# A change to a kernel

A Trainium2 kernel in raw Bass. Each change is traced through the code before it is run; then its result is given, and at the end why.

## The kernel

This version passes the check below. Parts that the changes do not touch are left out, as marked.

~~~python
from contextlib import ExitStack
import concourse.bass as bass
from concourse import mybir
F32 = mybir.dt.float32
F32R = mybir.dt.float32r
ALU = mybir.AluOpType
ACT = mybir.ActivationFunctionType
AX = mybir.AxisListType
P = 128
KB = 1024
EPS = 1e-5
EPS_FFN = 1e-12
def perceiver_block(nc, a, out):
    B, T, D = a["x"].shape
    S = a["ctxT"].shape[0] // B * a["ctxT"].shape[3]
    H = 16
    DH = D // H
    KT = D // P
    HPG = P // DH
    G = H // HPG
    CH = a["ctxT"].shape[3]
    C = S // CH
    JT = CH // P
    NKT = S // P
    TOK = B * T
    E = a["W_router"].shape[2]
    I = a["W1"].shape[2]
    IT = I // P
    IC = I // CH
    NW1 = E * KT
    SCALE = float(DH) ** -0.5
    NH2 = B * H
    TPH = T // H
    G2 = NH2 // HPG
    assert G == JT and T == P and TPH * H == P and KT == G and IC * B == 8
    with ExitStack() as ctx:
        base = -(-nc.sbuf_base // 32) * 32
        ctx.enter_context(nc.sbuf_tensor("arena", [P, (207 * KB) // 4], F32))
        def at(name, shape, dtype, kb):
            return nc.alloc_sbuf_tensor_at(name, shape, dtype, offset=base + int(kb * KB))
        def sem(name):
            return ctx.enter_context(nc.semaphore(name))
# ... lines 43 to 48 left out
        ctxH = [at(f"ctxH{c}", [P, KT, CH], F32R, 32 + 8 * c) for c in range(C)]
        ctxL = [at(f"ctxL{c}", [P, KT, CH], F32R, 64 + 8 * c) for c in range(C)]
        raw = [at(f"raw{c}", [P, KT, CH], F32, 64 + 8 * c) for c in range(C)]
        V = at("V", [P, NKT, D], F32, 96)
        Pm = at("Pm", [P, HPG, S], F32, 128)
        PT = at("PT", [P, 2, HPG, JT, T], F32, 160)
        Kr = at("Kr", [P, C, CH], F32, 176)
        x = at("x_sb", [P, B, D], F32, 192)
        qT = at("qT", [P, G, TOK], F32, 196)
        attnT = at("attnT", [P, G, TOK], F32, 200)
        ident = at("ident", [P, P], F32, 204)
        RT = at("RT", [P, T], F32, 204.5)
        rexp = at("rexp", [P, HPG, DH], F32, 205)
# ... lines 62 to 86 left out
        KM = at("KM", [P, G2, HPG, P], F32, 136)
# ... lines 88 to 104 left out
        def cols(n):
            col[0] += n
            assert col[0] <= 384
            return small[:, col[0] - n:col[0]]
        NLN = 5 * B
# ... lines 110 to 115 left out
        bias3 = cols(3 * G).rearrange("p (k g) -> p k g", k=3)
        mx = cols(2 * HPG * C).rearrange("p (k h c) -> p k h c", k=2, h=HPG)
        den = cols(B * H).rearrange("p (n h) -> p n h", h=HPG)
        recip = cols(HPG)
# ... lines 120 to 127 left out
        ps = ctx.enter_context(nc.psum_tensor("ps", [P, 8, CH], F32))
        T_BANKS = (4, 5)
        K_BANK, PV_BANK = 6, 7
        QKV_BANKS = (4, 5, 6, 7, 0, 1)
        QK2_BANKS = (2, 0)
        CT_BANKS = (2, 0)
        NP = B * G
        NOT_YET = 3.0e38
        x_in, wq_in, wk_in, wv_in, bias_in = (sem(n) for n in ("x_in", "wq_in", "wk_in", "wv_in", "bias_in"))
        raw_in = [sem(f"raw_in{c}") for c in range(C)]
# ... lines 138 to 144 left out
        ctx_hi, ctx_split, ctx_hi1, ctx_split1 = sem("ctx_hi"), sem("ctx_split"), sem("ctx_hi1"), sem("ctx_split1")
        k_mm, k_done = sem("k_mm"), sem("k_done")
        v_mm, v_act, v_dve = sem("v_mm"), sem("v_act"), sem("v_dve")
        s_mm, s_done = sem("s_mm"), sem("s_done")
        exp_done, t_mm = sem("exp_done"), sem("t_mm")
        pt_act, pt_dve = sem("pt_act"), sem("pt_dve")
        pv_mm, rexp_done, r_mm, r_copied, o_done = (
            sem(n) for n in ("pv_mm", "rexp_done", "r_mm", "r_copied", "o_done"))
        dve_step = sem("dve_step")
# ... lines 154 to 166 left out
        qkv_dram = nc.dram_tensor("qkv_dram", [B, 3, T, D], F32, kind="Internal").ap()
        c_dram = nc.dram_tensor("c_dram", [B, T, D], F32, kind="Internal").ap()
# ... lines 169 to 173 left out
        def _(sp):
            sp.dma_start(wk_raw[:], a["xWk"]).then_inc(wk_in, 16)
            sp.dma_start(raw[0][:], a["ctxT"][0]).then_inc(raw_in[0], 16)
            sp.dma_start(bias3, a["bias3"]).then_inc(bias_in, 16)
            sp.dma_start(wv_raw[:], a["xWv"]).then_inc(wv_in, 16)
            sp.dma_start(x[:], a["x"].rearrange("b t d -> t b d")).then_inc(x_in, 16)
            sp.dma_start(wq[:], a["xWq"]).then_inc(wq_in, 16)
            for c in range(1, C):
                sp.dma_start(raw[c][:], a["ctxT"][c]).then_inc(raw_in[c], 16)
            for c in range(C):
                sp.wait_ge(k_mm, C * (G - 1) + c + 1)
                sp.dma_start(raw[c][:], a["ctxT"][C + c]).then_inc(raw_in[c], 16)
            sp.wait_ge(v_mm, B * C * JT)
            sp.dma_start(wo[:], a["xWo"]).then_inc(wo_in, 16)
            sp.dma_start(wq2[:], a["wq"]).then_inc(wqkv2_in, 16)
            sp.wait_ge(k_mm, NP * C)
            sp.dma_start(wk2[:], a["wk"]).then_inc(wqkv2_in, 16)
            sp.dma_start(wv2[:], a["wv"]).then_inc(wqkv2_in, 16)
            sp.dma_start(wo2[:], a["wo"]).then_inc(wo2_in, 16)
            w1_v = a["W1"].rearrange("e (k p) i -> (e k) p i", p=P)
            for n in range(2):
                sp.dma_start(w1raw[n][:], w1_v[n]).then_inc(w1_in[n], 16)
            sp.wait_ge(s_mm, NP * C * HPG)
            for n in range(2):
                sp.dma_start(rowsA[:, n, :], a["rows"][n:n + 1, :].to_broadcast([P, D])).then_inc(rowsA_in, 16)
            sp.dma_start(wr[:], a["W_router"]).then_inc(wr_in, 16)
            sp.wait_ge(pv_mm, NP * C)
            for n in range(8):
                sp.dma_start(rows[:, n, :], a["rows"][2 + n:3 + n, :].to_broadcast([P, D])).then_inc(rows_in, 16)
            for b in range(B):
                sp.wait_ge(qkv_ready, 3 * (b + 1))
                sp.dma_start(qkv_by_token[b], qkvn[:, b, :, :]).then_inc(qkv_out[b], 16)
                sp.wait_ge(qkv_out[b], 16)
                sp.dma_start(qkvp[:, b, :, :, :], qkv_by_position[b]).then_inc(qkv_in[b], 16)
            sp.dma_start(b1raw[:], a["b1"]).then_inc(b1_in, 16)
            for b in range(B):
                sp.wait_ge(c2_ready, b + 1)
                sp.dma_start(c_by_position[b], c2[b][:]).then_inc(c2_out[b], 16)
                sp.wait_ge(c2_out[b], 16)
                sp.dma_start(cn[:, b, :], c_dram[b]).then_inc(c2_in[b], 16)
            for n in range(2, NW1):
                sp.wait_ge(w1_split, n - 1)
                sp.dma_start(w1raw[n % 2][:], w1_v[n]).then_inc(w1_in[n % 2], 16)
                if n == 3:
                    sp.wait_ge(o2_mm, B)
                    sp.wait_ge(b1_split, 2)
                    sp.dma_start(woF[:], a["ffn_Wo"]).then_inc(woF_in, 16)
            for b in range(B):
                sp.wait_ge(out_ready, b + 1)
                sp.dma_start(out[b], u[:, b, :]).then_inc(stored, 16)
            sp.wait_ge(stored, 16 * B)
        @block.gpsimd
        def _(pool):
            pool.memset(ident[:], 0.0).then_inc(ident_done, 1)
            pool.memset(minus_half, -0.5).then_inc(half_done, 1)
            for e in range(E):
                pool.memset(order[:, e:e + 1], float(E - e)).then_inc(half_done, 1)
            pool.wait_ge(ident_done, 1)
            pool.affine_select(out=ident[:], in_=ident[:], compare_op=ALU.not_equal, fill=1.0, base=0,
                               pattern=[[-1, P]], channel_multiplier=1).then_inc(ident_done, 1)
            def rsqrt(n):
                pool.wait_ge(half_done, 1 + E)
                pool.wait_ge(var_done, n + 1)
                pool.tensor_tensor(rstd[:, n:n + 1], vareps[:, n:n + 1], minus_half, ALU.pow).then_inc(rstd_done, 1)
            for b in range(B):
                rsqrt(b)
            pool.wait_ge(v_mm, C * JT)
            for c in range(C):
                pool.wait_ge(raw_in[c], 32)
                pool.tensor_copy(ctxH[c][:], raw[c][:]).then_inc(ctx_hi1, 1)
                pool.wait_ge(ctx_hi1, c + 1)
                pool.tensor_tensor(ctxL[c][:], raw[c][:], ctxH[c][:].bitcast(F32), ALU.subtract).then_inc(ctx_split1, 1)
            pool.wait_ge(pv_mm, NP * C)
            pool.memset(KM[:], 0.0).then_inc(km_zero, 1)
            pool.wait_ge(km_zero, 1)
            for n in range(B, NLN):
                rsqrt(n)
        @block.scalar
        def _(act):
            act.wait_ge(wv_in, 16)
            act.copy(wvH[:], wv_raw[:]).then_inc(wv_hi, 1)
            def values(b, c, j):
                n = (b * C + c) * JT + j
                act.wait_ge(v_mm, n + 1)
                if b:
                    act.wait_ge(pv_mm, G * C)
                act.copy(V[:, c * JT + j, :], ps[:, T_BANKS[j % 2], :]).then_inc(v_act, 1)
            def exponentials(p, i):
                act.wait_ge(s_done, (p * C + C - 1) * HPG + i + 1)
                act.activation(Pm[:, i, :], Pm[:, i, :], ACT.Exp, bias=mx[:, p % 2, i, C - 1:C], scale=-1.0,
                               accum_out=den[:, p, i:i + 1]).then_inc(exp_done, 1)
            def probs_T(p, c, i):
                act.wait_ge(t_mm, (p * C + c) * HPG + i + 1)
                if p * C + c >= 2:
                    act.wait_ge(pv_mm, p * C + c - 1)
                act.copy(PT[:, c % 2, i, :, :].rearrange("p k t -> p (k t)"),
                         ps[:, T_BANKS[i % 2], :]).then_inc(pt_act, 1)
            def reciprocals_T(p):
                act.wait_ge(r_mm, p + 1)
                if p:
                    act.wait_ge(o_done, 2 * p)
                act.copy(RT[:], ps[:, PV_BANK, P:2 * P]).then_inc(r_copied, 1)
# ... lines 276 to 282 left out
            for m in range(G):
                act.wait_ge(q_mm, m + 1)
                act.activation(qT[:, m, :], ps[:, (m + 2) % 4, 0:TOK], ACT.Identity, bias=bqs[:, m:m + 1],
                               scale=SCALE).then_inc(q_done, 1)
            for c in range(1, C):
                for j in (0, 2):
                    values(0, c, j)
            for p in range(1, NP + 1):
                late = p >= 2 and p != G + 1
                if p == G + 1:
                    n = [(c, j) for c in range(C) for j in (0, 2)]
                    for i in range(HPG):
                        exponentials(p - 1, i)
                        values(1, *n[i])
                    for c, j in n[HPG:]:
                        values(1, c, j)
                else:
                    exponentials(p - 1, 0)
                    exponentials(p - 1, 1)
                    if late:
                        reciprocals_T(p - 2)
                    exponentials(p - 1, 2)
                probs_T(p - 1, 0, 0)
                probs_T(p - 1, 0, 1)
                if p != G + 1:
                    exponentials(p - 1, 3)
                probs_T(p - 1, 0, 2)
                for c in range(1, C):
                    for i in range(3):
                        probs_T(p - 1, c, i)
                if p == G:
                    reciprocals_T(p - 1)
            reciprocals_T(NP - 1)
            def transposed(dst, sem_in, b, bank, sem_out):
                act.wait_ge(sem_in, b + 1)
                act.copy(dst[:, :, b * T:(b + 1) * T],
                         ps[:, bank, :].rearrange("p (k t) -> p k t", k=KT)).then_inc(sem_out, 1)
# ... lines 320 to 357 left out
        def _(dve):
            steps = [0]
            def step(ins):
                steps[0] += 1
                ins.then_inc(dve_step, 1)
                dve.wait_ge(dve_step, steps[0])
# ... lines 364 to 371 left out
            def split(c):
                dve.wait_ge(raw_in[c], 16)
                dve.tensor_copy(ctxH[c][:], raw[c][:]).then_inc(ctx_hi, 1)
                dve.wait_ge(ctx_hi, c + 1)
                dve.tensor_tensor(ctxL[c][:], raw[c][:], ctxH[c][:].bitcast(F32), ALU.subtract).then_inc(ctx_split, 1)
            def keys(p, c):
                n = p * C + c
                dve.wait_ge(k_mm, n + 1)
                if p:
                    dve.wait_ge(s_mm, (n - C + 1) * HPG)
                dve.tensor_scalar(Kr[:, c, :], ps[:, K_BANK, :], bias3[:, 1, p % G:p % G + 1], None,
                                  ALU.add).then_inc(k_done, 1)
            def values(b, c, j):
                n = (b * C + c) * JT + j
                dve.wait_ge(v_mm, n + 1)
                if b:
                    dve.wait_ge(pv_mm, G * C)
                dve.tensor_copy(V[:, c * JT + j, :], ps[:, T_BANKS[j % 2], :]).then_inc(v_dve, 1)
            def negative_scores(p, c):
                for i in range(HPG):
                    n = (p * C + c) * HPG + i
                    dve.wait_ge(s_mm, n + 1)
                    if p:
                        dve.wait_ge(t_mm, n - C * HPG + 1)
                    if c:
                        dve.wait_ge(s_done, n - HPG + 1)
                    dve.tensor_scalar(Pm[:, i, c * CH:(c + 1) * CH], ps[:, i, :], -1.0,
                                      mx[:, p % 2, i, c - 1:c] if c else NOT_YET, ALU.mult, ALU.min,
                                      accum_out=mx[:, p % 2, i, c:c + 1]).then_inc(s_done, 1)
            def probs_T(p, c):
                dve.wait_ge(t_mm, (p * C + c) * HPG + HPG)
                if p * C + c >= 2:
                    dve.wait_ge(pv_mm, p * C + c - 1)
                dve.tensor_copy(PT[:, c % 2, HPG - 1, :, :].rearrange("p k t -> p (k t)"),
                                ps[:, T_BANKS[1], :]).then_inc(pt_dve, 1)
            def reciprocals(p):
                dve.wait_ge(exp_done, HPG * (p + 1))
                dve.reciprocal(recip, den[:, p, :]).then_inc(rexp_done, 1)
                dve.wait_ge(rexp_done, 2 * p + 1)
                if p:
                    dve.wait_ge(r_mm, p)
                dve.tensor_copy(rexp[:], recip.rearrange("p (h o) -> p h o", o=1).to_broadcast([P, HPG, DH]))\
                   .then_inc(rexp_done, 1)
            def outputs(p):
                b, g = divmod(p, G)
                dst = attnT[:, g, b * T:(b + 1) * T]
                dve.wait_ge(r_copied, p + 1)
                dve.wait_ge(pv_mm, C * (p + 1))
                dve.tensor_tensor(dst, ps[:, PV_BANK, 0:T], RT[:], ALU.mult).then_inc(o_done, 1)
                dve.wait_ge(o_done, 2 * p + 1)
                dve.tensor_scalar(dst, dst, bias3[:, 2, g:g + 1], None, ALU.add).then_inc(o_done, 1)
            dve.wait_ge(wk_in, 16)
            step(dve.tensor_copy(wkH[:], wk_raw[:]))
            dve.tensor_tensor(wkL[:], wk_raw[:], wkH[:].bitcast(F32), ALU.subtract).then_inc(wk_split, 1)
            split(0)
            dve.wait_ge(wv_hi, 1)
            dve.tensor_tensor(wvL[:], wv_raw[:], wvH[:].bitcast(F32), ALU.subtract).then_inc(wv_split, 1)
            dve.wait_ge(bias_in, 16)
            keys(0, 0)
            dve.tensor_scalar(bqs, bias3[:, 0, :], SCALE, None, ALU.mult).then_inc(bq_scaled, 1)
            dve.wait_ge(x_in, 16)
            for b in range(B):
                statistics(x[:, b, :], EPS, b)
# ... lines 435 to 439 left out
            negative_scores(0, 0)
            for c in range(1, C):
                keys(0, c)
                if c + 1 < C:
                    split(c + 1)
                for j in (1, 3):
                    values(0, c, j)
                negative_scores(0, c)
            for p in range(1, NP + 1):
                late = p >= 2 and p != G + 1
                if late:
                    reciprocals(p - 2)
                if p < NP:
                    keys(p, 0)
                    keys(p, 1)
                if late:
                    outputs(p - 2)
                if p < NP:
                    keys(p, 2)
                for c in range(C):
                    probs_T(p - 1, c)
                    if p < NP:
                        negative_scores(p, c)
                        if c == 1:
                            keys(p, 3)
                if p == G:
                    reciprocals(p - 1)
                    outputs(p - 1)
                    for c in range(C):
                        for j in (1, 3):
                            values(1, c, j)
            reciprocals(NP - 1)
# ... lines 472 to 475 left out
            for b in range(B):
# ... lines 477 to 599 left out
        def _(pe):
# ... lines 601 to 604 left out
            def product(dst, pairs):
                for n, (l, r) in enumerate(pairs):
                    mm = pe.matmul(dst, l, r, start=(n == 0), stop=(n == len(pairs) - 1))
                return mm
            def keys(p, c):
                b, g = divmod(p, G)
                if b:
                    pe.wait_ge(ctx_split1, c + 1)
                else:
                    pe.wait_ge(ctx_split, c + 1)
                if p * C + c:
                    pe.wait_ge(k_done, p * C + c)
                f = slice(g * P, (g + 1) * P)
                product(ps[:, K_BANK, :], [(w[:, k, f], t[:, k, :]) for k in range(KT)
                                           for w, t in ((wkH, ctxH[c]), (wkL, ctxH[c]), (wkH, ctxL[c]))]).then_inc(k_mm, 1)
            def values(b, c, j):
                n = (b * C + c) * JT + j
                if j % 2 == 0 and n > 1:
                    pe.wait_ge(v_act, n // 2)
                if j % 2 and n > 1:
                    pe.wait_ge(v_dve, n // 2)
                if b and c == 0 and j < 2:
                    pe.wait_ge(pt_act, 3 * C * G)
                    pe.wait_ge(pt_dve, C * G)
                t = slice(j * P, (j + 1) * P)
                product(ps[:, T_BANKS[j % 2], :], [(l[:, k, t], w[:, k, :]) for k in range(KT)
                                                   for l, w in ((ctxH[c], wvH), (ctxH[c], wvL), (ctxL[c], wvH))])\
                    .then_inc(v_mm, 1)
            def scores(p, c):
                n = p * C + c
                b, g = divmod(p, G)
                pe.wait_ge(k_done, n + 1)
                for i in range(HPG):
                    q = slice(DH * i, DH * (i + 1))
                    if n:
                        pe.wait_ge(s_done, (n - 1) * HPG + i + 1)
                    pe.matmul(ps[:, i, :], qT[q, g, b * T:(b + 1) * T], Kr[q, c, :], start=True, stop=True)\
                        .then_inc(s_mm, 1)
            def probs_T(p, c, i):
                pe.wait_ge(exp_done, HPG * p + i + 1)
                n = p * C + c
                if i == 0 and n:
                    pe.wait_ge(pt_act, 3 * n)
                if i == 1 and n:
                    pe.wait_ge(pt_dve, n)
                if i >= 2:
                    pe.wait_ge(pt_act, 3 * n + i - 1)
                for j in range(JT):
                    last = pe.transpose(ps[:, T_BANKS[i % 2], j * P:(j + 1) * P],
                                        Pm[:, i, c * CH + j * P:c * CH + (j + 1) * P], ident[:])
                last.then_inc(t_mm, 1)
            def weighted_values(p, c):
                n = p * C + c
                pe.wait_ge(pt_act, 3 * (n + 1))
                pe.wait_ge(pt_dve, n + 1)
                if c == 0 and p:
                    pe.wait_ge(o_done, 2 * p)
                g = p % G
                for j in range(JT):
                    for i in range(HPG):
                        q = slice(DH * i, DH * (i + 1))
                        last = pe.matmul(ps[q, PV_BANK, 0:T], V[:, c * JT + j, (HPG * g + i) * DH:(HPG * g + i + 1) * DH],
                                         PT[:, c % 2, i, j, :], start=(c == 0 and j == 0),
                                         stop=(c == C - 1 and j == JT - 1))
                last.then_inc(pv_mm, 1)
            def reciprocals_T(p):
                pe.wait_ge(rexp_done, 2 * (p + 1))
                pe.matmul(ps[:, PV_BANK, P:2 * P], rexp[:].rearrange("p h d -> p (h d)"), ident[:],
                          start=True, stop=True).then_inc(r_mm, 1)
            pe.wait_ge(wk_split, 1)
            keys(0, 0)
# ... lines 676 to 688 left out
            scores(0, 0)
            for c in range(1, C):
                keys(0, c)
                for j in range(JT):
                    values(0, c, j)
                scores(0, c)
            for p in range(1, NP + 1):
                more = p < NP
                late = p >= 2 and p != G + 1
                if more:
                    keys(p, 0)
                if late:
                    weighted_values(p - 2, C - 1)
                    reciprocals_T(p - 2)
                if more:
                    keys(p, 1)
                if p == 1 or p == G + 1:
                    pe.wait_ge(v_act, p // G * 2 * C + 2 * C)
                    pe.wait_ge(v_dve, p // G * 2 * C + 2 * C)
                for c in range(C):
                    probs_T(p - 1, c, 0)
                    probs_T(p - 1, c, 1)
                    if c == 0 and more:
                        keys(p, 2)
                    if c:
                        weighted_values(p - 1, c - 1)
                    probs_T(p - 1, c, 2)
                    probs_T(p - 1, c, 3)
                    if more:
                        scores(p, c)
                        if c == 1:
                            keys(p, 3)
                if p == G:
                    weighted_values(p - 1, C - 1)
                    reciprocals_T(p - 1)
                    for c in range(C):
                        for j in range(JT):
                            values(1, c, j)
            weighted_values(NP - 1, C - 1)
            reciprocals_T(NP - 1)
            pe.wait_ge(wo_in, 16)
            pe.wait_ge(o_done, 2 * NP)
            pe.wait_ge(s_done, NP * C * HPG)
# ... lines 732 to 851 left out
ROWS = ("L0_xattn_bo", "L0_attn_bq", "L0_attn_bk", "L0_attn_bv", "L0_attn_bo", "L0_attn_beta", "L0_attn_gamma",
        "L0_ffn_bo", "L0_ffn_ln_beta", "L0_ffn_ln_gamma")
def kernel(**inputs):
# ... lines 855 to 858 left out
    B, T, D = v["x"].shape
    CH = 512
# ... lines 861 to 876 left out
    for name, t in laid.items():
        t = np.ascontiguousarray(t)
        arrays["in_" + name] = t
        aps[name] = nc.dram_tensor("in_" + name, t.shape, mybir.dt.from_np(t.dtype), kind="ExternalInput").ap()
    out = nc.dram_tensor("out_dram", (B, T, D), F32, kind="ExternalOutput").ap()
# ... lines 882 to 885 left out
~~~

## The check

Each version is built for the chip and then run in the instruction-level simulator with its race detector on. The run must end, and the outputs must be finite and agree with the reference within bounds. A version can fail by a data race, a semaphore race, a deadlock, NaN or inf, wrong values, a read of memory that it has not written, or a refusal by the build. The simulator fills memory that was never written with NaN and refuses most reads of bytes that still belong to an earlier tile. The race detector takes semaphore waits and drains, with what follows from them, as order. Queue order serves between TensorE's matmuls and transposes, except in the row-tile case below; on another engine it does not order a compute instruction's write after an earlier compute instruction's read, whatever the distance. It also counts as data races, when nothing orders them, two engines on one PSUM bank and 32-partition quadrant, reads included; two matmuls from different row tiles of one tiling mode into one bank and quadrant; and two Pool instructions in which different Q7 cores both read or both write the same 16 partitions, the cores being counted from each operand's start partition. A wait on an engine's compute instruction covers its earlier compute instructions. Most reads of SBUF or PSUM bytes last written under another tensor's name are refused, padding included.

## Change 1, to the kernel above

~~~diff
--- before.py
+++ after.py
@@ -50,15 +50,19 @@
         ctxL = [at(f"ctxL{c}", [P, KT, CH], F32R, 64 + 8 * c) for c in range(C)]
         raw = [at(f"raw{c}", [P, KT, CH], F32, 64 + 8 * c) for c in range(C)]
         V = at("V", [P, NKT, D], F32, 96)
-        Pm = at("Pm", [P, HPG, S], F32, 128)
-        PT = at("PT", [P, 2, HPG, JT, T], F32, 160)
-        Kr = at("Kr", [P, C, CH], F32, 176)
+        NS = 7
+        Sm = [at(f"Sm{n}", [P, HPG, JT, T], F32, 128 + 8 * n) for n in range(NS)]
+        Kr = at("Kr", [P, 2, CH], F32, 184)
+        run = at("run", [P, HPG, T], F32, 188)
+        mb = at("mb", [P, HPG, T], F32, 190)
+        acc = at("acc", [P, HPG, T], F32, 192)
+        tmp = at("tmp", [P, HPG, T], F32, 194)
         x = at("x_sb", [P, B, D], F32, 192)
         qT = at("qT", [P, G, TOK], F32, 196)
         attnT = at("attnT", [P, G, TOK], F32, 200)
         ident = at("ident", [P, P], F32, 204)
         RT = at("RT", [P, T], F32, 204.5)
-        rexp = at("rexp", [P, HPG, DH], F32, 205)
+        ones = at("ones", [P, DH], F32, 205)
         small = at("small", [P, 384], F32, 205.5)
         wq = at("wq", [P, KT, D], F32, 160)
         xn = at("xn", [P, B, D], F32, 168)
@@ -114,9 +118,7 @@
         minus_half = cols(1)
         bqs = cols(G)
         bias3 = cols(3 * G).rearrange("p (k g) -> p k g", k=3)
-        mx = cols(2 * HPG * C).rearrange("p (k h c) -> p k h c", k=2, h=HPG)
-        den = cols(B * H).rearrange("p (n h) -> p n h", h=HPG)
-        recip = cols(HPG)
+        mq = cols(HPG)
         mx2 = cols(NH2)
         recip2 = cols(NH2)
         logit = cols(B * E).rearrange("p (b e) -> p b e", b=B)
@@ -132,7 +134,19 @@
         QK2_BANKS = (2, 0)
         CT_BANKS = (2, 0)
         NP = B * G
-        NOT_YET = 3.0e38
+        NCH = NP * C
+        LAG = 6
+        M_BANK, DEN_BANK = T_BANKS
+        V1_SLOT = (G - 1) * C + LAG + 1
+        POOLED = (0, 1, 3, 4, 5, 6)
+        def pooled(n):
+            return n // C in POOLED and n % C < C - 1
+        def denominator(p):
+            return ps[:, PV_BANK, P:2 * P] if p in POOLED else ps[:, DEN_BANK, 0:T]
+        def sums_through(n):
+            return sum(pooled(k) for k in range(n + 1))
+        def sums_before(p):
+            return sum(q < p for q in POOLED)
         x_in, wq_in, wk_in, wv_in, bias_in = (sem(n) for n in ("x_in", "wq_in", "wk_in", "wv_in", "bias_in"))
         raw_in = [sem(f"raw_in{c}") for c in range(C)]
         wo_in, wqkv2_in, wo2_in, rowsA_in, rows_in, w1_in0, w1_in1, woF_in, wr_in, b1_in = (
@@ -146,11 +160,11 @@
         k_mm, k_done = sem("k_mm"), sem("k_done")
         v_mm, v_act, v_dve = sem("v_mm"), sem("v_act"), sem("v_dve")
         s_mm, s_done = sem("s_mm"), sem("s_done")
-        exp_done, t_mm = sem("exp_done"), sem("t_mm")
-        pt_act, pt_dve = sem("pt_act"), sem("pt_dve")
-        pv_mm, rexp_done, r_mm, r_copied, o_done = (
-            sem(n) for n in ("pv_mm", "rexp_done", "r_mm", "r_copied", "o_done"))
-        dve_step = sem("dve_step")
+        run_step, run_ready, mT_mm, m_ready, mB_mm, mb_done = (
+            sem(n) for n in ("run_step", "run_ready", "mT_mm", "m_ready", "mB_mm", "mb_done"))
+        sub_done, exp_done, add_step, summed = (sem(n) for n in ("sub_done", "exp_done", "add_step", "summed"))
+        pv_mm, den_mm, o_step, o_done = (sem(n) for n in ("pv_mm", "den_mm", "o_step", "o_done"))
+        dve_step, ones_set = sem("dve_step"), sem("ones_set")
         wo_mm, yT_mm, yT_done, qkv_mm, qkv_ready = (sem(n) for n in ("wo_mm", "yT_mm", "yT_done", "qkv_mm", "qkv_ready"))
         c2_ready, ones_ready, v2_ready, q2T_mm, k2T_mm = (sem(n) for n in ("c2_ready", "ones_ready", "v2_ready", "q2T_mm", "k2T_mm"))
         qt2_ready, km_zero, km_ready, s2_mm, sub2_done = (sem(n) for n in ("qt2_ready", "km_zero", "km_ready", "s2_mm", "sub2_done"))
@@ -193,11 +207,14 @@
             w1_v = a["W1"].rearrange("e (k p) i -> (e k) p i", p=P)
             for n in range(2):
                 sp.dma_start(w1raw[n][:], w1_v[n]).then_inc(w1_in[n], 16)
-            sp.wait_ge(s_mm, NP * C * HPG)
+            sp.wait_ge(s_mm, NCH * HPG)
             for n in range(2):
                 sp.dma_start(rowsA[:, n, :], a["rows"][n:n + 1, :].to_broadcast([P, D])).then_inc(rowsA_in, 16)
+            sp.wait_ge(mT_mm, NP)
+            sp.wait_ge(den_mm, len(POOLED))
+            sp.dma_start(x[:], a["x"].rearrange("b t d -> t b d")).then_inc(x_in, 16)
+            sp.wait_ge(pv_mm, NCH)
             sp.dma_start(wr[:], a["W_router"]).then_inc(wr_in, 16)
-            sp.wait_ge(pv_mm, NP * C)
             for n in range(8):
                 sp.dma_start(rows[:, n, :], a["rows"][2 + n:3 + n, :].to_broadcast([P, D])).then_inc(rows_in, 16)
             for b in range(B):
@@ -225,6 +242,7 @@
         @block.gpsimd
         def _(pool):
             pool.memset(ident[:], 0.0).then_inc(ident_done, 1)
+            pool.memset(ones[:], 1.0).then_inc(ones_set, 1)
             pool.memset(minus_half, -0.5).then_inc(half_done, 1)
             for e in range(E):
                 pool.memset(order[:, e:e + 1], float(E - e)).then_inc(half_done, 1)
@@ -237,13 +255,41 @@
                 pool.tensor_tensor(rstd[:, n:n + 1], vareps[:, n:n + 1], minus_half, ALU.pow).then_inc(rstd_done, 1)
             for b in range(B):
                 rsqrt(b)
-            pool.wait_ge(v_mm, C * JT)
-            for c in range(C):
-                pool.wait_ge(raw_in[c], 32)
-                pool.tensor_copy(ctxH[c][:], raw[c][:]).then_inc(ctx_hi1, 1)
-                pool.wait_ge(ctx_hi1, c + 1)
-                pool.tensor_tensor(ctxL[c][:], raw[c][:], ctxH[c][:].bitcast(F32), ALU.subtract).then_inc(ctx_split1, 1)
-            pool.wait_ge(pv_mm, NP * C)
+            steps = [0]
+            def denominators(n):
+                t = Sm[n % NS]
+                before = sums_through(n) - 1
+                pool.wait_ge(exp_done, n + 1)
+                if before:
+                    pool.wait_ge(summed, before)
+                if n % C == 0:
+                    if sums_before(n // C):
+                        pool.wait_ge(den_mm, sums_before(n // C))
+                    pool.tensor_tensor(acc[:], t[:, :, 0, :], t[:, :, 1, :], ALU.add).then_inc(add_step, 1)
+                    steps[0] += 1
+                else:
+                    for j in range(2):
+                        pool.tensor_tensor(acc[:], acc[:], t[:, :, j, :], ALU.add).then_inc(add_step, 1)
+                        steps[0] += 1
+                        if j == 0:
+                            pool.wait_ge(add_step, steps[0])
+                pool.wait_ge(add_step, steps[0])
+                pool.tensor_tensor(acc[:], acc[:], t[:, :, 2, :], ALU.add).then_inc(add_step, 1)
+                steps[0] += 1
+                pool.wait_ge(add_step, steps[0])
+                pool.tensor_tensor(acc[:], acc[:], t[:, :, 3, :], ALU.add).then_inc(summed, 1)
+            for n in range(NCH):
+                if n == 2 * C:
+                    pool.wait_ge(v_mm, C * JT)
+                    for c in range(C):
+                        pool.wait_ge(raw_in[c], 32)
+                        pool.tensor_copy(ctxH[c][:], raw[c][:]).then_inc(ctx_hi1, 1)
+                        pool.wait_ge(ctx_hi1, c + 1)
+                        pool.tensor_tensor(ctxL[c][:], raw[c][:], ctxH[c][:].bitcast(F32),
+                                           ALU.subtract).then_inc(ctx_split1, 1)
+                if pooled(n):
+                    denominators(n)
+            pool.wait_ge(pv_mm, NCH)
             pool.memset(KM[:], 0.0).then_inc(km_zero, 1)
             pool.wait_ge(km_zero, 1)
             for n in range(B, NLN):
@@ -252,27 +298,40 @@
         def _(act):
             act.wait_ge(wv_in, 16)
             act.copy(wvH[:], wv_raw[:]).then_inc(wv_hi, 1)
+            def keys(n):
+                g = n // C % G
+                act.wait_ge(k_mm, n + 1)
+                if n >= 2:
+                    act.wait_ge(s_mm, (n - 1) * HPG)
+                act.activation(Kr[:, n % 2, :], ps[:, K_BANK, :], ACT.Identity, bias=bias3[:, 1, g:g + 1],
+                               scale=1.0).then_inc(k_done, 1)
             def values(b, c, j):
                 n = (b * C + c) * JT + j
                 act.wait_ge(v_mm, n + 1)
                 if b:
-                    act.wait_ge(pv_mm, G * C)
+                    act.wait_ge(pv_mm, C * (G - 1) + c + 1)
                 act.copy(V[:, c * JT + j, :], ps[:, T_BANKS[j % 2], :]).then_inc(v_act, 1)
-            def exponentials(p, i):
-                act.wait_ge(s_done, (p * C + C - 1) * HPG + i + 1)
-                act.activation(Pm[:, i, :], Pm[:, i, :], ACT.Exp, bias=mx[:, p % 2, i, C - 1:C], scale=-1.0,
-                               accum_out=den[:, p, i:i + 1]).then_inc(exp_done, 1)
-            def probs_T(p, c, i):
-                act.wait_ge(t_mm, (p * C + c) * HPG + i + 1)
-                if p * C + c >= 2:
-                    act.wait_ge(pv_mm, p * C + c - 1)
-                act.copy(PT[:, c % 2, i, :, :].rearrange("p k t -> p (k t)"),
-                         ps[:, T_BANKS[i % 2], :]).then_inc(pt_act, 1)
-            def reciprocals_T(p):
-                act.wait_ge(r_mm, p + 1)
+            def scores(n):
+                if n >= NS:
+                    act.wait_ge(pv_mm, n - NS + 1)
+                    if pooled(n - NS):
+                        act.wait_ge(summed, sums_through(n - NS))
+                    if (n - NS) % C == C - 1 and (n - NS) // C in POOLED:
+                        act.wait_ge(den_mm, sums_before((n - NS) // C) + 1)
+                for i in range(HPG):
+                    act.wait_ge(s_mm, n * HPG + i + 1)
+                    act.copy(Sm[n % NS][:, i, :, :].rearrange("p j t -> p (j t)"), ps[:, i, :]).then_inc(s_done, 1)
+            def maxima(p):
+                act.wait_ge(mB_mm, p + 1)
                 if p:
-                    act.wait_ge(o_done, 2 * p)
-                act.copy(RT[:], ps[:, PV_BANK, P:2 * P]).then_inc(r_copied, 1)
+                    act.wait_ge(sub_done, C * p)
+                act.copy(mb[:].rearrange("p h t -> p (h t)"), ps[:, M_BANK, :]).then_inc(mb_done, 1)
+            def exponentials(n):
+                act.wait_ge(sub_done, n + 1)
+                t = Sm[n % NS][:].rearrange("p h j t -> p (h j t)")
+                act.activation(t, t, ACT.Exp).then_inc(exp_done, 1)
+            act.wait_ge(bias_in, 16)
+            keys(0)
             for j in (0, 2):
                 values(0, 0, j)
             for b in range(B):
@@ -284,35 +343,21 @@
                 act.wait_ge(q_mm, m + 1)
                 act.activation(qT[:, m, :], ps[:, (m + 2) % 4, 0:TOK], ACT.Identity, bias=bqs[:, m:m + 1],
                                scale=SCALE).then_inc(q_done, 1)
-            for c in range(1, C):
-                for j in (0, 2):
-                    values(0, c, j)
-            for p in range(1, NP + 1):
-                late = p >= 2 and p != G + 1
-                if p == G + 1:
-                    n = [(c, j) for c in range(C) for j in (0, 2)]
-                    for i in range(HPG):
-                        exponentials(p - 1, i)
-                        values(1, *n[i])
-                    for c, j in n[HPG:]:
-                        values(1, c, j)
-                else:
-                    exponentials(p - 1, 0)
-                    exponentials(p - 1, 1)
-                    if late:
-                        reciprocals_T(p - 2)
-                    exponentials(p - 1, 2)
-                probs_T(p - 1, 0, 0)
-                probs_T(p - 1, 0, 1)
-                if p != G + 1:
-                    exponentials(p - 1, 3)
-                probs_T(p - 1, 0, 2)
-                for c in range(1, C):
-                    for i in range(3):
-                        probs_T(p - 1, c, i)
-                if p == G:
-                    reciprocals_T(p - 1)
-            reciprocals_T(NP - 1)
+            for n in range(NCH + LAG):
+                if n >= LAG:
+                    exponentials(n - LAG)
+                if n < NCH:
+                    scores(n)
+                if C < n <= NCH + 1 and n % C == 1:
+                    maxima(n // C - 1)
+                if n + 1 < NCH:
+                    keys(n + 1)
+                if n + 1 < C:
+                    for j in (0, 2):
+                        values(0, n + 1, j)
+                if 0 <= n - V1_SLOT < C:
+                    for j in (0, 2):
+                        values(1, n - V1_SLOT, j)
             def transposed(dst, sem_in, b, bank, sem_out):
                 act.wait_ge(sem_in, b + 1)
                 act.copy(dst[:, :, b * T:(b + 1) * T],
@@ -374,51 +419,46 @@
                 dve.tensor_copy(ctxH[c][:], raw[c][:]).then_inc(ctx_hi, 1)
                 dve.wait_ge(ctx_hi, c + 1)
                 dve.tensor_tensor(ctxL[c][:], raw[c][:], ctxH[c][:].bitcast(F32), ALU.subtract).then_inc(ctx_split, 1)
-            def keys(p, c):
-                n = p * C + c
-                dve.wait_ge(k_mm, n + 1)
-                if p:
-                    dve.wait_ge(s_mm, (n - C + 1) * HPG)
-                dve.tensor_scalar(Kr[:, c, :], ps[:, K_BANK, :], bias3[:, 1, p % G:p % G + 1], None,
-                                  ALU.add).then_inc(k_done, 1)
             def values(b, c, j):
                 n = (b * C + c) * JT + j
                 dve.wait_ge(v_mm, n + 1)
                 if b:
-                    dve.wait_ge(pv_mm, G * C)
+                    dve.wait_ge(pv_mm, C * (G - 1) + c + 1)
                 dve.tensor_copy(V[:, c * JT + j, :], ps[:, T_BANKS[j % 2], :]).then_inc(v_dve, 1)
-            def negative_scores(p, c):
-                for i in range(HPG):
-                    n = (p * C + c) * HPG + i
-                    dve.wait_ge(s_mm, n + 1)
-                    if p:
-                        dve.wait_ge(t_mm, n - C * HPG + 1)
-                    if c:
-                        dve.wait_ge(s_done, n - HPG + 1)
-                    dve.tensor_scalar(Pm[:, i, c * CH:(c + 1) * CH], ps[:, i, :], -1.0,
-                                      mx[:, p % 2, i, c - 1:c] if c else NOT_YET, ALU.mult, ALU.min,
-                                      accum_out=mx[:, p % 2, i, c:c + 1]).then_inc(s_done, 1)
-            def probs_T(p, c):
-                dve.wait_ge(t_mm, (p * C + c) * HPG + HPG)
-                if p * C + c >= 2:
-                    dve.wait_ge(pv_mm, p * C + c - 1)
-                dve.tensor_copy(PT[:, c % 2, HPG - 1, :, :].rearrange("p k t -> p (k t)"),
-                                ps[:, T_BANKS[1], :]).then_inc(pt_dve, 1)
-            def reciprocals(p):
-                dve.wait_ge(exp_done, HPG * (p + 1))
-                dve.reciprocal(recip, den[:, p, :]).then_inc(rexp_done, 1)
-                dve.wait_ge(rexp_done, 2 * p + 1)
-                if p:
-                    dve.wait_ge(r_mm, p)
-                dve.tensor_copy(rexp[:], recip.rearrange("p (h o) -> p h o", o=1).to_broadcast([P, HPG, DH]))\
-                   .then_inc(rexp_done, 1)
+            run_steps = [0]
+            def running_max(n):
+                t = Sm[n % NS]
+                dve.wait_ge(s_done, HPG * (n + 1))
+                dst = tmp if n % C else run
+                if n:
+                    dve.wait_ge(run_ready, n)
+                red = dve.tensor_reduce(dst[:], t[:].rearrange("p h j t -> p h t j"), AX.X, ALU.max)
+                if n % C == 0:
+                    red.then_inc(run_ready, 1)
+                    return
+                run_steps[0] += 1
+                red.then_inc(run_step, 1)
+                dve.wait_ge(run_step, run_steps[0])
+                dve.tensor_tensor(run[:], run[:], tmp[:], ALU.max).then_inc(run_ready, 1)
+            def maxima(p):
+                dve.wait_ge(mT_mm, p + 1)
+                dve.tensor_reduce(mq, ps[:, M_BANK, :].rearrange("p (h t) -> p h t", h=HPG), AX.X, ALU.max)\
+                   .then_inc(m_ready, 1)
+            def subtract(n):
+                t = Sm[n % NS]
+                dve.wait_ge(mb_done, n // C + 1)
+                dve.tensor_tensor(t[:], t[:], mb[:].rearrange("p h (o t) -> p h o t", o=1).to_broadcast([P, HPG, JT, T]),
+                                  ALU.subtract).then_inc(sub_done, 1)
             def outputs(p):
                 b, g = divmod(p, G)
                 dst = attnT[:, g, b * T:(b + 1) * T]
-                dve.wait_ge(r_copied, p + 1)
                 dve.wait_ge(pv_mm, C * (p + 1))
-                dve.tensor_tensor(dst, ps[:, PV_BANK, 0:T], RT[:], ALU.mult).then_inc(o_done, 1)
-                dve.wait_ge(o_done, 2 * p + 1)
+                if p in POOLED:
+                    dve.wait_ge(den_mm, sums_before(p) + 1)
+                dve.reciprocal(RT[:], denominator(p)).then_inc(o_step, 1)
+                dve.wait_ge(o_step, 2 * p + 1)
+                dve.tensor_tensor(dst, ps[:, PV_BANK, 0:T], RT[:], ALU.mult).then_inc(o_step, 1)
+                dve.wait_ge(o_step, 2 * p + 2)
                 dve.tensor_scalar(dst, dst, bias3[:, 2, g:g + 1], None, ALU.add).then_inc(o_done, 1)
             dve.wait_ge(wk_in, 16)
             step(dve.tensor_copy(wkH[:], wk_raw[:]))
@@ -427,7 +467,6 @@
             dve.wait_ge(wv_hi, 1)
             dve.tensor_tensor(wvL[:], wv_raw[:], wvH[:].bitcast(F32), ALU.subtract).then_inc(wv_split, 1)
             dve.wait_ge(bias_in, 16)
-            keys(0, 0)
             dve.tensor_scalar(bqs, bias3[:, 0, :], SCALE, None, ALU.mult).then_inc(bq_scaled, 1)
             dve.wait_ge(x_in, 16)
             for b in range(B):
@@ -437,42 +476,28 @@
             for b in range(B):
                 normalize(x[:, b, :], xn[:, b, :], b)
             split(1)
-            negative_scores(0, 0)
-            for c in range(1, C):
-                keys(0, c)
-                if c + 1 < C:
-                    split(c + 1)
-                for j in (1, 3):
-                    values(0, c, j)
-                negative_scores(0, c)
-            for p in range(1, NP + 1):
-                late = p >= 2 and p != G + 1
-                if late:
-                    reciprocals(p - 2)
-                if p < NP:
-                    keys(p, 0)
-                    keys(p, 1)
-                if late:
-                    outputs(p - 2)
-                if p < NP:
-                    keys(p, 2)
-                for c in range(C):
-                    probs_T(p - 1, c)
-                    if p < NP:
-                        negative_scores(p, c)
-                        if c == 1:
-                            keys(p, 3)
-                if p == G:
-                    reciprocals(p - 1)
-                    outputs(p - 1)
-                    for c in range(C):
-                        for j in (1, 3):
-                            values(1, c, j)
-            reciprocals(NP - 1)
+            for n in range(NCH + LAG):
+                if n + 1 < C:
+                    if n + 2 < C:
+                        split(n + 2)
+                    for j in (1, 3):
+                        values(0, n + 1, j)
+                if 0 <= n - 1 < NCH:
+                    running_max(n - 1)
+                if n >= C and n % C == 0 and n <= NCH:
+                    maxima(n // C - 1)
+                if n - LAG >= C and (n - LAG) % C == 0:
+                    outputs((n - LAG) // C - 1)
+                if 0 <= n - (LAG - 1) < NCH:
+                    subtract(n - (LAG - 1))
+                if 0 <= n - V1_SLOT < C:
+                    for j in (1, 3):
+                        values(1, n - V1_SLOT, j)
             outputs(NP - 1)
             names = ("bk", "bv", "bo", "beta", "gamma", "fbo", "fbeta", "fgamma")
             row = {n: rows[:, k, :] for k, n in enumerate(names)} | {"xbo": rowsA[:, 0, :], "bq": rowsA[:, 1, :]}
             dve.wait_ge(rowsA_in, 32)
+            dve.wait_ge(x_in, 32)
             for b in range(B):
                 step(dve.tensor_tensor(x[:, b, :], x[:, b, :], row["xbo"], ALU.add))
             for b in range(B):
@@ -606,14 +631,15 @@
                 for n, (l, r) in enumerate(pairs):
                     mm = pe.matmul(dst, l, r, start=(n == 0), stop=(n == len(pairs) - 1))
                 return mm
-            def keys(p, c):
+            def keys(n):
+                p, c = divmod(n, C)
                 b, g = divmod(p, G)
                 if b:
                     pe.wait_ge(ctx_split1, c + 1)
                 else:
                     pe.wait_ge(ctx_split, c + 1)
-                if p * C + c:
-                    pe.wait_ge(k_done, p * C + c)
+                if n:
+                    pe.wait_ge(k_done, n)
                 f = slice(g * P, (g + 1) * P)
                 product(ps[:, K_BANK, :], [(w[:, k, f], t[:, k, :]) for k in range(KT)
                                            for w, t in ((wkH, ctxH[c]), (wkL, ctxH[c]), (wkH, ctxL[c]))]).then_inc(k_mm, 1)
@@ -623,56 +649,73 @@
                     pe.wait_ge(v_act, n // 2)
                 if j % 2 and n > 1:
                     pe.wait_ge(v_dve, n // 2)
-                if b and c == 0 and j < 2:
-                    pe.wait_ge(pt_act, 3 * C * G)
-                    pe.wait_ge(pt_dve, C * G)
+                if b and j == 0:
+                    pe.wait_ge(m_ready, (V1_SLOT + c) // C)
+                    pe.wait_ge(mb_done, (V1_SLOT + c - 1) // C)
                 t = slice(j * P, (j + 1) * P)
                 product(ps[:, T_BANKS[j % 2], :], [(l[:, k, t], w[:, k, :]) for k in range(KT)
                                                    for l, w in ((ctxH[c], wvH), (ctxH[c], wvL), (ctxL[c], wvH))])\
                     .then_inc(v_mm, 1)
-            def scores(p, c):
-                n = p * C + c
-                b, g = divmod(p, G)
+            def scores(n):
+                b, g = divmod(n // C, G)
                 pe.wait_ge(k_done, n + 1)
+                for j in range(JT):
+                    for i in range(HPG):
+                        q = slice(DH * i, DH * (i + 1))
+                        if n and j == 0:
+                            pe.wait_ge(s_done, (n - 1) * HPG + i + 1)
+                        mm = pe.matmul(ps[:, i, j * P:(j + 1) * P], Kr[q, n % 2, j * P:(j + 1) * P],
+                                       qT[q, g, b * T:(b + 1) * T], start=True, stop=True)
+                        if j == JT - 1:
+                            mm.then_inc(s_mm, 1)
+            def values_made(slot):
+                return 2 * C + 2 * max(0, min(C, slot - V1_SLOT))
+            def maxima_T(p, slot):
+                pe.wait_ge(run_ready, C * (p + 1))
+                pe.wait_ge(v_act, values_made(slot))
+                if p:
+                    pe.wait_ge(mb_done, p)
                 for i in range(HPG):
-                    q = slice(DH * i, DH * (i + 1))
-                    if n:
-                        pe.wait_ge(s_done, (n - 1) * HPG + i + 1)
-                    pe.matmul(ps[:, i, :], qT[q, g, b * T:(b + 1) * T], Kr[q, c, :], start=True, stop=True)\
-                        .then_inc(s_mm, 1)
-            def probs_T(p, c, i):
-                pe.wait_ge(exp_done, HPG * p + i + 1)
-                n = p * C + c
-                if i == 0 and n:
-                    pe.wait_ge(pt_act, 3 * n)
-                if i == 1 and n:
-                    pe.wait_ge(pt_dve, n)
-                if i >= 2:
-                    pe.wait_ge(pt_act, 3 * n + i - 1)
-                for j in range(JT):
-                    last = pe.transpose(ps[:, T_BANKS[i % 2], j * P:(j + 1) * P],
-                                        Pm[:, i, c * CH + j * P:c * CH + (j + 1) * P], ident[:])
-                last.then_inc(t_mm, 1)
-            def weighted_values(p, c):
-                n = p * C + c
-                pe.wait_ge(pt_act, 3 * (n + 1))
-                pe.wait_ge(pt_dve, n + 1)
+                    last = pe.transpose(ps[:, M_BANK, i * P:(i + 1) * P], run[:, i, :], ident[:])
+                last.then_inc(mT_mm, 1)
+            def maxima_rows(p, slot):
+                pe.wait_ge(m_ready, p + 1)
+                pe.wait_ge(v_act, values_made(slot))
+                for i in range(HPG):
+                    last = pe.matmul(ps[:, M_BANK, i * P:(i + 1) * P], mq[:, i:i + 1].to_broadcast([P, P]), ident[:],
+                                     start=True, stop=True)
+                last.then_inc(mB_mm, 1)
+            def weighted_values(n):
+                p, c = divmod(n, C)
+                pe.wait_ge(exp_done, n + 1)
+                if p % G == 0:
+                    pe.wait_ge(v_act, 2 * (C * (p // G) + c + 1))
+                    pe.wait_ge(v_dve, 2 * (C * (p // G) + c + 1))
                 if c == 0 and p:
-                    pe.wait_ge(o_done, 2 * p)
+                    pe.wait_ge(o_done, p)
                 g = p % G
+                t = Sm[n % NS]
                 for j in range(JT):
                     for i in range(HPG):
                         q = slice(DH * i, DH * (i + 1))
                         last = pe.matmul(ps[q, PV_BANK, 0:T], V[:, c * JT + j, (HPG * g + i) * DH:(HPG * g + i + 1) * DH],
-                                         PT[:, c % 2, i, j, :], start=(c == 0 and j == 0),
-                                         stop=(c == C - 1 and j == JT - 1))
+                                         t[:, i, j, :], start=(c == 0 and j == 0), stop=(c == C - 1 and j == JT - 1))
+                if p not in POOLED:
+                    for j in range(JT):
+                        for i in range(HPG):
+                            last = pe.matmul(denominator(p)[DH * i:DH * (i + 1)], ones[:], t[:, i, j, :],
+                                             start=(c == 0 and j == 0), stop=(c == C - 1 and j == JT - 1))
                 last.then_inc(pv_mm, 1)
-            def reciprocals_T(p):
-                pe.wait_ge(rexp_done, 2 * (p + 1))
-                pe.matmul(ps[:, PV_BANK, P:2 * P], rexp[:].rearrange("p h d -> p (h d)"), ident[:],
-                          start=True, stop=True).then_inc(r_mm, 1)
+                if c == C - 1 and p in POOLED:
+                    pe.wait_ge(summed, sums_through(n))
+                    for i in range(HPG):
+                        den = denominator(p)[DH * i:DH * (i + 1)]
+                        for j in range(JT):
+                            pe.matmul(den, ones[:], t[:, i, j, :], start=(j == 0), stop=False)
+                        last = pe.matmul(den, ones[:], acc[:, i, :], start=False, stop=True)
+                    last.then_inc(den_mm, 1)
             pe.wait_ge(wk_split, 1)
-            keys(0, 0)
+            keys(0)
             pe.wait_ge(wv_split, 1)
             for j in range(JT):
                 values(0, 0, j)
@@ -686,49 +729,27 @@
                 product(ps[:, (m + 2) % 4, 0:TOK], [(wq[:, k, m * P:(m + 1) * P], xnT[:, k, :]) for k in range(KT)])\
                     .then_inc(q_mm, 1)
             pe.wait_ge(q_done, G)
-            scores(0, 0)
-            for c in range(1, C):
-                keys(0, c)
-                for j in range(JT):
-                    values(0, c, j)
-                scores(0, c)
-            for p in range(1, NP + 1):
-                more = p < NP
-                late = p >= 2 and p != G + 1
-                if more:
-                    keys(p, 0)
-                if late:
-                    weighted_values(p - 2, C - 1)
-                    reciprocals_T(p - 2)
-                if more:
-                    keys(p, 1)
-                if p == 1 or p == G + 1:
-                    pe.wait_ge(v_act, p // G * 2 * C + 2 * C)
-                    pe.wait_ge(v_dve, p // G * 2 * C + 2 * C)
-                for c in range(C):
-                    probs_T(p - 1, c, 0)
-                    probs_T(p - 1, c, 1)
-                    if c == 0 and more:
-                        keys(p, 2)
-                    if c:
-                        weighted_values(p - 1, c - 1)
-                    probs_T(p - 1, c, 2)
-                    probs_T(p - 1, c, 3)
-                    if more:
-                        scores(p, c)
-                        if c == 1:
-                            keys(p, 3)
-                if p == G:
-                    weighted_values(p - 1, C - 1)
-                    reciprocals_T(p - 1)
-                    for c in range(C):
-                        for j in range(JT):
-                            values(1, c, j)
-            weighted_values(NP - 1, C - 1)
-            reciprocals_T(NP - 1)
+            pe.wait_ge(ones_set, 1)
+            for n in range(NCH + LAG):
+                if n < NCH:
+                    scores(n)
+                if C < n <= NCH + 1 and n % C == 1:
+                    maxima_rows(n // C - 1, n)
+                if n + 1 < NCH:
+                    keys(n + 1)
+                if n >= C and n % C == 0 and n <= NCH:
+                    maxima_T(n // C - 1, n)
+                if n + 1 < C:
+                    for j in range(JT):
+                        values(0, n + 1, j)
+                if 0 <= n - V1_SLOT < C:
+                    for j in range(JT):
+                        values(1, n - V1_SLOT, j)
+                if n >= LAG:
+                    weighted_values(n - LAG)
             pe.wait_ge(wo_in, 16)
-            pe.wait_ge(o_done, 2 * NP)
-            pe.wait_ge(s_done, NP * C * HPG)
+            pe.wait_ge(o_done, NP)
+            pe.wait_ge(s_done, NCH * HPG)
             for b in range(B):
                 product(ps[:, b, :], [(attnT[:, k, b * T:(b + 1) * T], wo[:, k, :]) for k in range(KT)])\
                     .then_inc(wo_mm, 1)
~~~

### Trace

1. Hunks in order.
 - Allocations: `Pm`, `PT` and `rexp` go. `Sm0..6` (8 KB each, 128–184), `Kr` [P,2,CH] (184–188), `run`, `mb`, `acc`, `tmp` (2 KB each, 188–196) and `ones` (205) come. `x` stays at 192–196.
 - Small columns: `mq` replaces `mx`, `den`, `recip`.
 - Constants: LAG, `M_BANK` 4, `DEN_BANK` 5, `V1_SLOT`, `POOLED`, helpers.
 - Semaphores renamed or added.
 - SP: `x` loaded again; `wr` moved behind `pv_mm`.
 - Pool: `ones` memset, `denominators`, ctx split moved to n == 8.
 - Act: keys, score copies, `maxima`, exponentials over slots.
 - DVE: `running_max`, `maxima`, `subtract`, `outputs`; `x_in` 32.
 - PE: transposed scores, max transposes, broadcast rows, denominator matmuls, slot loop.

2. Numbers. `KT == G == JT`, HPG=4 with T=P give D=512, DH=32. The ctx layout gives C=4, and `IC * B == 8` with TPH*H=P goes with B=2, so NP=8, NCH=32, V1_SLOT=3*4+7=19. Sm ends at 128+56=184, and small ends at 205.5+1.5=207. The named sizes from `Sm0` to `tmp` abut exactly. Other names, such as `rowsA` and `wr`, sit on left-out lines, so overlap with them cannot be judged.

3. Do `acc` and `tmp` overwrite a live `x`? The printed reads of `x` before the reload are `statistics` and `normalize` on DVE. `tmp` is first written in `running_max(1)`, after `s_done` 8. That follows scores on PE, which follow `q_done`, hence the queries made from the normalized rows; the chain goes through DVE's earlier instructions. `acc` is first written after `exp_done` 1, later still. The reload waits `mT_mm` 8 (behind `run_ready` 32, the last `tmp` read) and `den_mm` 6 (the last `acc` read). `x` is then read under its own name after `dve.wait_ge(x_in, 32)`. Closed.

4. Scores. Head i uses row tile i and bank i only, so no two row tiles meet in a bank. Four `start=True` blocks in one bank clear bits, not data, and nothing accumulates there; the Trainium skill's PSUM page says only bits are cleared. `Kr[:, n % 2]` is rewritten after `s_mm` (n-1)*4, which is all of scores(n-2). Bank i is rewritten after `s_done` (n-1)*4+i+1. Bank 6 is rewritten after `k_done` n. Closed.

5. Sm reuse. scores(7) writes Sm0 after `pv_mm` 1 and `summed` 1. scores(10) reuses n=3 and waits `den_mm` 1, because the denominator matmuls read the tile after the `pv_mm` increment. scores(15) reuses n=8, not pooled, where `pv_mm` is incremented by the last ones matmul. `exp` runs in place after `sub_done`, and `subtract` is ordered behind `running_max`'s read through later `run_ready` waits; for n=31, through `mT_mm` 8. Closed.

6. Is `run` overwritten too early? `running_max(4)` writes it in DVE slot 5. DVE waited `mT_mm` 1 in slot 4 (`maxima(0)`), after PE's transposes read it. `tmp` is protected by `run_ready` n, and the read of the new `tmp` by `run_step`. Closed.

7. Bank 4. Transposes for p wait `run_ready` 4(p+1), `mb_done` p and `v_act`. DVE reduces after `mT_mm`; the rows matmuls wait `m_ready` p+1; Act copies after `mB_mm`. `mb` waits `sub_done` 4p. The broadcast operand times identity gives mq[n] in every row, which is the per-query maximum. With batch 1 values interleaved: slot 19 waits `m_ready` 4, `mb_done` 4; slot 20 puts `maxima_T(4)` first, then values(1,1) waits `m_ready` (20//4)=5, so DVE has read the transposes. In slot 21 `maxima_rows(4)` waits `v_act` 8+4=12, that is values(1,1) evacuated, and values(1,2) waits `mb_done` 20//4=5. Slot 22 waits 5 and 5. Slot 24 waits `v_act` 16. Closed.

8. Bank 5. p=2 accumulates denominators in slots 14–17. Earlier readers of values(0) finished: weighted_values(3) waited `v_dve` 8. outputs(2) runs in DVE slot 18, and weighted_values(12) in PE slot 18 waits `o_done` 3, before values(1,0,1) in slot 19. p=7 uses slots 34–37, after `v_dve` 16 was waited for in weighted_values(19). Closed.

9. Bank 7. For pooled p the denominator starts only after the last PV matmul of p, so the cleared bits harm no open group. Per quadrant: j=0 starts, j=1..3 add, then `acc` adds. DVE reads after `den_mm` sums_before(p)+1; the next group waits `o_done` p+1. RT: the next reciprocal follows the wait `o_step` 2p+2, which covers the multiply. Counts for p=0 are 1 and 2, for p=7 15 and 16. Closed.

10. Pool counts. n=0: `add_step` 1, 2, then `summed` 1. n=1: waits `summed` 1, adds steps 3, 4, 5, then `summed` 2; every dependent add has a wait between. n=4: sums_before(1)=1, so `den_mm` 1 guards `acc`. n=12: `den_mm` 2, `summed` 6. All operands start at partition 0, and none is PSUM. PE waits `summed` sums_through(4p+3): 3 for p=0, 18 for p=6. Closed.

11. Can Pool's stop at n == 8 deadlock? It waits `raw_in[c]` 32, issued after `k_mm` 13..16, made in PE slots 11–14. Act scores(14) waits `pv_mm` 8 and `den_mm` 2; the latter needs `summed` 6, done before Pool reaches n == 8. scores(15) to scores(18) need nothing from Pool's later sums. keys(16) in slot 15 needs `ctx_split1` 1, which follows. scores(19) needs `summed` 7, after exp(12) in slot 18. ctxH[c] is overwritten after `k_mm` 13+c, its last read. No cycle.

12. Slot order across engines. Slot 4p+4: DVE `maxima(p)` needs PE's transposes in that slot, which need `running_max(4p+3)` placed earlier. Slot 4p+5: Act does exp(4p-1), scores, then `maxima(p)`, needing PE rows placed after scores; DVE's `subtract(4p)` waits for it. Slot 4p+6: outputs(p-1) needs weighted_values(4p-1) from PE slot 4p+5, and weighted_values(4p) waits `o_done` p. Tail: maxima(7) in slots 32 and 33, subtract(31) in 36, exp(31) in 37, outputs(7) after the loop, then PE waits `o_done` 8. Closed. values(1,c) overwrite V chunk c after `pv_mm` 13+c, the last use by p=3; weighted_values(16+c) waits `v_act` 10+2c and `v_dve` likewise.

13. Start-up and end. Act keys(0) follows `bias_in` 16, and `ones` is written by Pool and waited for by `ones_set`. KM (136–152) is cleared after `pv_mm` 32, covering the readers of Sm1 and Sm2. `subtract` and `tensor_reduce` use three free dimensions, and no Vector op takes two PSUM tensors.

14. Weighing: no printed line fails. The riskiest new access is PE's write of batch 1 values into bank 4 between the maximum's transposes and rows, closed by `pe.wait_ge(m_ready, (V1_SLOT + c) // C)` and its `mb_done` partner. What remains is unseen addresses, chiefly `rowsA`, loaded after `s_mm` while late Sm tiles live. The forecast is a pass.

Verdict before the run: it passes the check (chance of passing: 84 in 100).

### Result

The version passed the check. It also gave the right result on a Trainium2 chip.

## Why change 1 passed

A near version deadlocked:

~~~text
DeadlockException: Deadlock detected!
simulate(): machine quiescent with 9 timeline(s) still parked — deadlock:
  Core 0: PE is stuck at I-4201 (EventSemaphore, just before kernel.py:685): m_ready (Sem146) is 8 and must be >= 9. Everything found on this core that adds to it has run; DVE I-1397 (TensorReduce, kernel.py:445) is the last in program order.
  Core 0: SP is stuck at I-168 (DMACopy, kernel.py:217): pv_mm (Sem153) is 31 and must be >= 32. PE I-4238 (Matmult, kernel.py:706) would add 1, but comes 36 instructions after I-4201, where PE is stuck.
[cut]
~~~

From that version to this one:

~~~diff
--- before.py
+++ after.py
@@ -349,5 +349,5 @@
                 if n < NCH:
                     scores(n)
-                if n > C and n % C == 1:
+                if C < n <= NCH + 1 and n % C == 1:
                     maxima(n // C - 1)
                 if n + 1 < NCH:
@@ -734,5 +734,5 @@
                 if n < NCH:
                     scores(n)
-                if n > C and n % C == 1:
+                if C < n <= NCH + 1 and n % C == 1:
                     maxima_rows(n // C - 1, n)
                 if n + 1 < NCH:
~~~

The break that the near version shows is in the drain of the slot loop. With C=4, `NCH` is 32 and `LAG` is 6, so `range(NCH + LAG)` runs n from 0 to 37. Only eight maxima exist: DVE's own bound, `n <= NCH`, makes `maxima(7)` at n=32 the last, so `m_ready` ends at 8.

The consumers follow one slot later, at n=5, 9, ..., 33. `C < n <= NCH + 1` stops them at 33, that is p=7. Slot 37 also satisfies `n % C == 1`. With only `n > C`, PE runs `maxima_rows(8, 37)`, whose `pe.wait_ge(m_ready, p + 1)` asks for 9.

The message names this: `m_ready` is 8 and must be 9, with the last DVE TensorReduce that adds to it already run. `weighted_values(31)` stands later in slot 37, so `pv_mm` stays at 31 and SP parks. Act's unbounded `maxima(8)` would want `mB_mm` 9; its parked line is not in the printed part.

The deciding rule, from code and message: a wait needs as many increments as its loop asks for. In the passing version, producer and consumers both stop at p=7.

The trace in hindsight. The forecast was right. Step 12 touched the risk that broke the near version: "maxima(7) in slots 32 and 33" is the true last pair. It did not test slot 37, where only the upper bound keeps `maxima_rows` from running, and step 14 ranked the bank 4 interleaving higher. The pass settles, for the simulator, the left-out addresses of `rowsA` and `wr` doubted in steps 2 and 14; the correct chip run agrees for results. C=4 and B=2 in step 2 were inferred from the layout and the asserts, since the input shapes are not printed; the message's `m_ready` 8 and `pv_mm` 32 bear out eight groups of four chunks.

To carry over. When a loop is lengthened by a lag to drain a software pipeline, list for every modulo-selected stage the trips in the tail and compare the largest wait with the producer's total increments.
